# A change to a kernel

A Trainium2 kernel in raw Bass. Each change is traced through the code before it is run; then its result is given, and at the end why.

## The inputs

From the reference program:

~~~python
kernel_name = 'mk_vit_tower_cls_d2_tok_img512_r4_780754'
~~~

The reference program's inputs, by name, type and shape:

~~~text
x: float32 [16, 1, 128, 128]
cls_tok: float32 [1, 1, 128]
L0_tok_W1_w: float32 [128, 256]
L0_tok_W1_b: float32 [128]
L0_tok_W1_sw: float32 [128, 256]
L0_tok_W1_sb: float32 [128]
L0_tok_W2_w: float32 [128, 256]
L0_tok_W2_b: float32 [128]
L0_tok_W2_sw: float32 [128, 256]
L0_tok_W2_sb: float32 [128]
L0_tok_W3_w: float32 [128, 128]
L0_tok_W3_b: float32 [128]
L0_tok_eps_in1: float32 [256]
L0_tok_eps_out1: float32 [128]
L0_tok_eps_in2: float32 [256]
L0_tok_eps_out2: float32 [128]
L0_attn_w: float32 [511]
L0_attn_uv_w: float32 [128, 640]
L0_attn_o_w: float32 [256, 128]
L0_attn_gamma: float32 [2, 128]
L0_attn_beta: float32 [2, 128]
L0_attn_g: float32 []
L0_attn_res_scale: float32 [128]
L0_ffn_Wq: float32 [512, 128]
L0_ffn_bq: float32 [512]
L0_ffn_ln_g: float32 [64]
L0_ffn_ln_b: float32 [64]
L0_ffn_keys0: float32 [64, 32]
L0_ffn_keys1: float32 [64, 32]
L0_ffn_expert_down: float32 [4096, 128]
L0_ffn_expert_up: float32 [4096, 128]
L1_attn_Wq: float32 [128, 128]
L1_attn_Wk: float32 [128, 128]
L1_attn_Wv: float32 [128, 128]
L1_attn_Wo: float32 [128, 128]
L1_attn_W1: float32 [512, 128]
L1_attn_b1: float32 [512]
L1_attn_W2: float32 [128, 512]
L1_attn_b2: float32 [128]
L1_attn_g1: float32 [128]
L1_attn_be1: float32 [128]
L1_attn_g2: float32 [128]
L1_attn_be2: float32 [128]
L1_ffn_Wr: float32 [128, 8]
L1_ffn_br: float32 [8]
L1_ffn_W1: float32 [8, 128, 512]
L1_ffn_b1: float32 [8, 512]
L1_ffn_W2: float32 [8, 512, 128]
L1_ffn_b2: float32 [8, 128]
~~~

## The kernel

This version passes the check below. Parts that the changes do not touch are left out, as marked.

~~~python
from contextlib import ExitStack
import numpy as np
import concourse.bass as bass
from concourse import mybir
F32 = mybir.dt.float32
BF16 = mybir.dt.bfloat16
U32 = mybir.dt.uint32
F32R = mybir.dt.float32r
ALU = mybir.AluOpType
ACT = mybir.ActivationFunctionType
AX = mybir.AxisListType
P = 128
IMAGES = 16
PATCHES = 64
SEQ = PATCHES + 1
T = IMAGES * SEQ
Q = T // 4
HALF = 2 * Q
EIGHTH = Q // 2
NORMS = 320
CHUNK = IMAGES * PATCHES // 4
TILE = 104
NT = T // TILE
HEADS = 8
KEYS = 64
TOP = 16
LISTS = 2 * HEADS
DVE_A = 2
ACT_B = 7
ACT_EARLY = 5
DVE_B = 31
ROW_LEN = [TOP // (r + 1) for r in range(TOP)]
ROW_AT = [sum(ROW_LEN[:r]) for r in range(TOP)]
CAND = sum(ROW_LEN)
PAIR = 2 * CAND
PAIRS = HEADS // 2
QUAD = 4
GROUPS = TILE // QUAD
PER_BANK = 9
EA, EB = 4, 32
PARTS = 3
HD = 16
EXPERTS = 8
BIG = -1e30
ROUND = 12582912.0
COLS = {}
# ... lines 47 to 51 left out
NCOLS = sum(n for _, n in COLS.values())
LOADS = {
# ... lines 54 to 64 left out
def build(nc, I, y):
    with ExitStack() as ctx:
        start = {}
        def sb(name, shape, dt=F32):
            start[name] = -(-nc.sbuf_base // 32) * 32
            return ctx.enter_context(nc.sbuf_tensor(name, shape, dt))
        def rounded(name, place, at, *shape):
            return nc.alloc_sbuf_tensor_at(name, [P, *shape], F32R, offset=start[place] + 4 * at)
        def view(arena, at, *shape):
            n = int(np.prod(shape))
            names = " ".join("abcd"[:len(shape)])
            v = arena[:, at:at + n]
            if len(shape) == 1:
                return v
            return v.rearrange(f"p ({names}) -> p {names}", **dict(zip("abcd", shape)))
        sems = {}
        def sem(name):
            if name not in sems:
                sems[name] = ctx.enter_context(nc.semaphore(name))
            return sems[name]
        PS = ctx.enter_context(nc.psum_tensor("PS", [P, 8 * 512], F32))
        B = PS[:, :].rearrange("p (b n) -> p b n", b=8)
        L = {}
# ... lines 88 to 90 left out
        cols = L["cols"]
        def col(name, k=0):
            at = COLS[name][0] + k
            return cols[:, at:at + 1]
# ... lines 95 to 97 left out
        qln = view(arena1, 0, 4, T)
# ... lines 99 to 107 left out
        sq2 = view(arena2, 0, 4, T)
# ... lines 109 to 122 left out
        arena5 = sb("arena5", [P, IMAGES * HEADS * (HD + 1)])
# ... lines 124 to 144 left out
        inv = sb("inv", [P, Q])
# ... lines 146 to 207 left out
        def hold(eng, semaphore, value):
            eng.wait_ge(semaphore, value)
            eng.sem_inc(sem("held"), 1)
        def loaded(eng, name):
            eng.wait_ge(sem("in_" + group_of[name]), 16 * len(LOADS[group_of[name]]))
        def images(ap, n):
            return ap.rearrange("p (i s) -> p i s", i=n)
        def high_part(dve, out, x):
            return dve.tensor_copy(out, x)
        def halves(ap, hf):
            return ap[:, hf * HALF:(hf + 1) * HALF].rearrange("p (q n) -> p q n", q=2)
        def banks(first):
            return B[:, first:first + 2, 0:Q]
        def spread(pe, stat, x, at, n, bank):
            for q in range(4):
                last = pe.matmul(B[32 * q:32 * q + 32, bank, 0:n], L[stat][:, :], x[:, at + q * n:at + (q + 1) * n],
                                 start=True, stop=True)
            return last
        def gathered(pe, x, n, bank):
            for q in range(4):
                at = q * n % Q
                last = pe.matmul(B[:, bank + q * n // Q, at:at + n], L["back"][:, q, :], x, start=True, stop=True)
            return last
        def quarter(ap, c):
            return ap[:, c * Q:(c + 1) * Q]
        def ln_centre(pe, c, x):
            pe.matmul(B[:, 2 * c, 0:Q], L["centre"][:, :], quarter(x, c), start=True, stop=True) \
              .then_inc(sem("ln_centred"), 1)
        def ln_variance(pe, n, c):
            pe.wait_ge(sem("ln_squared"), 4 * n + c + 1)
            spread(pe, "mean", sq, c * Q, SEQ, 2 * c + 1).then_inc(sem("ln_variance"), 1)
        def ln_back(pe, n, c):
            pe.wait_ge(sem("ln_inverse"), 4 * n + c + 1)
            gathered(pe, inv[:, c * SEQ:(c + 1) * SEQ], SEQ, 2 * c + 1).then_inc(sem("ln_rstd"), 1)
        def ln_tensor(pe, n, x, ready, count):
            for c in range(4):
                pe.wait_ge(sem(ready), count(c))
                ln_centre(pe, c, x)
            for c in range(4):
                ln_variance(pe, n, c)
            for c in range(4):
                ln_back(pe, n, c)
        def ln_square(act, n, c):
            act.wait_ge(sem("ln_centred"), 4 * n + c + 1)
            act.activation(quarter(sq, c), B[:, 2 * c, 0:Q], ACT.Square).then_inc(sem("ln_squared"), 1)
        def ln_deviation(act, n, c):
            act.wait_ge(sem("ln_variance"), 4 * n + c + 1)
            act.activation(dev[:, c * SEQ:(c + 1) * SEQ], B[:, 2 * c + 1, 0:SEQ], ACT.Sqrt, bias=col("eps")) \
               .then_inc(sem("ln_std"), 1)
        def ln_scalar(act, n):
            warm(act, ACT.Sqrt, n)
            for c in range(4):
                ln_square(act, n, c)
            for c in range(4):
                ln_deviation(act, n, c)
        def ln_copy(dve, n, c, out):
            dve.wait_ge(sem("ln_squared"), 4 * n + c + 1)
            dve.tensor_copy(quarter(out, c), B[:, 2 * c, 0:Q]).then_inc(sem("ln_out"), 1)
        def ln_invert(dve, n, c):
            dve.wait_ge(sem("ln_std"), 4 * n + c + 1)
            dve.reciprocal(inv[:, c * SEQ:(c + 1) * SEQ], dev[:, c * SEQ:(c + 1) * SEQ]).then_inc(sem("ln_inverse"), 1)
        def ln_scale(dve, n, c, out):
            dve.wait_ge(sem("ln_rstd"), 4 * n + c + 1)
            dve.wait_ge(sem("ln_out"), 4 * n + c + 1)
            dve.tensor_tensor(quarter(out, c), quarter(out, c), B[:, 2 * c + 1, 0:Q], ALU.mult) \
               .then_inc(sem("ln_done"), 1)
        def ln_vector(dve, n, out):
            for c in range(4):
                ln_copy(dve, n, c, out)
            for c in range(4):
                ln_invert(dve, n, c)
            for c in range(4):
                ln_scale(dve, n, c, out)
        def warm(act, func, k):
            act.activation(warmed[:, k:k + 1], col("eps"), func)
        LN_GAU, LN_KEYS, LN_BLOCK, LN_POST1, LN_POST2, LN_MOE = range(6)
        @block.sync
        def _(sp):
            for name in group_of:
                if name == "mw1":
                    sp.wait_ge(sem("pk_scattered"), NT)
                sp.dma_start(L[name][tuple(slice(None) for _ in I[name].shape)], I[name]).then_inc(sem("in_" + group_of[name]), 16)
            sp.wait_ge(sem("out_ready"), 4)
            sp.dma_start(y, h[:, :]).then_inc(sem("out_stored"), 16)
            sp.wait_ge(sem("out_stored"), 16)
        @block.gpsimd
        def _(pool):
# ... lines 295 to 301 left out
            def onehot_weights(first=0):
                for a in range(first, EA):
                    last = pool.tensor_tensor(
                        aw[:, a].rearrange("p q c t -> p q (c t)"),
                        ah[:, a].rearrange("p c t -> p (c t)").unsqueeze(1).to_broadcast([PAIR, PARTS, PAIRS * TILE]),
                        xt[:, 0:PARTS * PAIRS, :].rearrange("p (q c) t -> p q (c t)", q=PARTS), ALU.mult)
                last.then_inc(sem("pk_aw"), 1)
            def scaled_values(i):
                hold(pool, sem("pk_index"), i + 1)
                pool.tensor_tensor(vi[:, 0], vi[:, 0], rn[:, bass.ds(i * LISTS, LISTS)].unsqueeze(2)
                                   .to_broadcast([TILE, LISTS, TOP]), ALU.mult).then_inc(sem("pk_values"), 1)
            def onehots(i):
                hold(pool, sem("pk_ab"), i * 3 + 3)
                for b in range(DVE_B, EB):
                    last = pool.tensor_scalar(bt[:, :, :, b, :], eb.rearrange("p (c j g) -> p c j g", c=PAIRS, j=QUAD),
                                              float(b), None, ALU.is_equal)
                last.then_inc(sem("pk_bt_pool"), 1)
            def weight_parts(i):
                parts = x4b[:, :, :].rearrange("p k (h c) -> p k h c", h=HEADS)
                hold(pool, sem("pk_sum"), i * 2 + 2)
                pool.tensor_tensor(wn[:, :, :], wu[:, :, :], wr[:, :].unsqueeze(2).to_broadcast([TILE, HEADS, CAND]),
                                   ALU.mult).then_inc(sem("pk_weights"), 1)
                hold(pool, sem("pk_part0"), i + 1)
                pool.tensor_tensor(rem[:, :, :], wn[:, :, :], parts[:, 0], ALU.subtract).then_inc(sem("pk_rem"), 1)
                hold(pool, sem("pk_part1"), i + 1)
                pool.tensor_tensor(parts[:, 2], rem[:, :, :], parts[:, 1], ALU.subtract).then_inc(sem("pk_part2"), 1)
            def pool_tile(i, prev):
                scaled_values(i)
                if prev:
                    pool.wait_ge(sem("pk_ah"), i)
                    onehot_weights()
                    onehots(i - 1)
                weight_parts(i)
# ... lines 335 to 339 left out
            onehot_weights(DVE_A)
            def rotated(hf):
                for k, out in ((0, qr), (1, kr1)):
                    pool.wait_ge(sem("rot_parts"), 4 * hf + 2 * k + 2)
                    pool.tensor_tensor(out[:, hf * HALF:(hf + 1) * HALF], rot[:, k, 0], rot[:, k, 1], ALU.add) \
                        .then_inc(sem("rot_done"), 1)
            def head_keys(i, u):
                pool.tensor_copy(qb[:, u, :], qr[:, bass.ds(i * SEQ, SEQ)]).then_inc(sem("at_operands"), 1)
                pool.tensor_tensor(
                    km[:, u, :, :], kr1[:, bass.ds(i * SEQ, SEQ)].unsqueeze(1).to_broadcast([P, HEADS, SEQ]),
                    L["headmask"][:, :].unsqueeze(2).to_broadcast([P, HEADS, SEQ]), ALU.mult) \
                    .then_inc(sem("at_operands"), 1)
# ... lines 352 to 380 left out
        def _(act):
# ... lines 382 to 390 left out
            for c in range(4):
                act.wait_ge(sem("tok_linear"), 2 * c + 2)
                act.activation(gexp[:, c, :], B[:, c, 0:CHUNK], ACT.Exp, bias=bn[:, 0:1]).then_inc(sem("tok_exp"), 1)
            ln_scalar(act, LN_GAU)
            for c in range(4):
                act.wait_ge(sem("ln_done"), 4 * LN_GAU + c + 1)
                act.activation(quarter(sq, c), quarter(xn, c), ACT.Square).then_inc(sem("l2_squared"), 1)
            for c in range(4):
                act.wait_ge(sem("l2_sum"), c + 1)
# ... lines 400 to 415 left out
            def gau_relu(c):
                act.wait_ge(sem("gau_biased"), c + 1)
                act.activation(relu[:, c % 2], biased[:, c % 2], ACT.Relu, scale=float(1.0 / np.sqrt(np.float32(P)))) \
                   .then_inc(sem("gau_relu"), 1)
            for c in range(0, 4, 2):
                gau_silu(c)
                gau_silu(c + 1)
                gau_relu(c)
                gau_relu(c + 1)
            ln_scalar(act, LN_KEYS)
            def queries(i):
                act.activation(qt[:, :, :], qln[:, :, bass.ds(i * TILE, TILE)], ACT.Copy).then_inc(sem("pk_qt"), 1)
            def squares(m):
                act.wait_ge(sem("q_centred"), m + 1)
                act.activation(halves(sq, m % 2), banks(2 * (m % 2)), ACT.Square, bias=bqc[:, m // 2:m // 2 + 1]) \
                   .then_inc(sem("q_squared"), 1)
            def deviation(m):
                act.wait_ge(sem("q_variance"), m + 1)
                act.activation(dev[:, m % 2 * EIGHTH:(m % 2 + 1) * EIGHTH], B[:, 4 + 2 * (m % 2), 0:EIGHTH], ACT.Sqrt, bias=col("eps")) \
                   .then_inc(sem("q_std"), 1)
            def affine(m):
                hf = m % 2
                act.wait_ge(sem("q_z"), m + 1)
                for out, func in ((qln, ACT.Identity), (sq2, ACT.Square)):
                    act.activation(out[:, m // 2, hf * HALF:(hf + 1) * HALF], z[:, hf, :], func,
                                   bias=col("lnb"), scale=col("lng")).then_inc(sem("q_ln"), 1)
            squares(0)
            deviation(0)
            for m in range(8):
                if m + 1 < 8:
                    squares(m + 1)
                if m:
                    affine(m - 1)
                if m + 1 < 8:
                    deviation(m + 1)
            act.wait_ge(sem("q_ln"), 14)
            queries(0)
            affine(7)
            def scores_out(i):
                act.wait_ge(sem("pk_scores"), i + 1)
                act.activation(s1[:, :, :].rearrange("p l e -> p (l e)"), PS[0:TILE, 0:LISTS * KEYS], ACT.Copy) \
                   .then_inc(sem("pk_s1"), 1)
            def indices_out(i):
                act.wait_ge(sem("pk_index"), i + 1)
                act.activation(vi[:, 1].rearrange("p l r -> p (l r)"), iu[:, :, :].rearrange("p l r -> p (l r)"),
                               ACT.Copy).then_inc(sem("pk_indices"), 1)
            def transposed_out(i):
                for k in range(2):
                    act.wait_ge(sem("pk_turned"), i * 2 + k + 1)
                    act.activation(xt[:, 8 * k:8 * k + 8, :].rearrange("p k t -> p (k t)"),
                                   PS[0:PAIR, (2 + k) * 512:(3 + k) * 512].bitcast(BF16)[:, 0:8 * TILE], ACT.Copy) \
                       .then_inc(sem("pk_xt"), 1)
            def softmax_terms(i):
                act.wait_ge(sem("pk_mneg"), i + 1)
                for k in range(HEADS):
                    last = act.activation(ex[:, k, :], cc[:, k, :], ACT.Exp, bias=mneg[:, k:k + 1])
                last.then_inc(sem("pk_exp"), 1)
                act.wait_ge(sem("pk_m"), i * 3 + 3)
                for k in range(HEADS):
                    last = act.activation(me[:, k, :], mm[:, k, :], ACT.Exp, bias=mneg[:, k:k + 1],
                                          accum_out=wz[:, k:k + 1])
                last.then_inc(sem("pk_total"), 1)
            def expert_out(i):
                act.wait_ge(sem("pk_cand"), i * 7 + 7)
                act.activation(x4b[:, PARTS, :], cc[:, HEADS:, :].rearrange("p h c -> p (h c)"), ACT.Copy) \
                   .then_inc(sem("pk_expert"), 1)
            def weight_parts(i):
                act.wait_ge(sem("pk_weights"), i + 1)
                act.activation(x4b[:, 0, :], wn[:, :, :].rearrange("p h c -> p (h c)"), ACT.Copy) \
                   .then_inc(sem("pk_part0"), 1)
                act.wait_ge(sem("pk_rem"), i + 1)
                act.activation(x4b[:, 1, :], rem[:, :, :].rearrange("p h c -> p (h c)"), ACT.Copy) \
                   .then_inc(sem("pk_part1"), 1)
            def b_onehots(i, first, end):
                act.wait_ge(sem("pk_ab"), i * 3 + 3)
                at = COLS["minus"][0]
                for b in range(first, end):
                    last = act.activation(far[:, b, :], eb[:, :], ACT.Abs, bias=cols[0:PAIR, at + b:at + b + 1])
                last.then_inc(sem("pk_far"), 1)
                act.wait_ge(sem("pk_far"), i * 2 + (1 if first == 0 else 2))
                for b in range(first, end):
                    last = act.activation(bt[:, :, :, b, :], far[:, b, :].rearrange("p (c j g) -> p c j g", c=PAIRS, j=QUAD),
                                          ACT.Relu, scale=-1.0, bias=1.0)
                last.then_inc(sem("pk_bt_act"), 1)
            def act_tile(i, prev, more):
                if not prev:
                    indices_out(i)
                if more:
                    act.wait_ge(sem("pk_scores"), i + 1)
                    queries(i + 1)
                if prev:
                    transposed_out(i - 1)
                if more:
                    act.wait_ge(sem("pk_lists"), i + 1)
                    scores_out(i + 1)
                if prev:
                    indices_out(i)
                    b_onehots(i - 1, 0, ACT_EARLY)
                softmax_terms(i)
                if prev:
                    b_onehots(i - 1, ACT_EARLY, ACT_B)
                expert_out(i)
                weight_parts(i)
            scores_out(0)
            act.wait_ge(sem("q_norm2"), 8)
            n = NT // 2 * LISTS
            for hf in range(2):
                act.activation(qn[:, hf * n:(hf + 1) * n], B[0:TILE, 7 - 2 * hf, NORMS:NORMS + n], ACT.Sqrt) \
                   .then_inc(sem("q_norm"), 1)
            for t in range(NT):
                act.wait_ge(sem("pk_inner"), t + 1)
                for j in range(QUAD):
                    r = slice(EB * j, EB * (j + 1))
                    src = B[r, 4 + t % 4, 0:EA * TILE].rearrange("p (a j g) -> p a j g", a=EA, j=QUAD)[:, :, j, :]
                    last = act.activation(gelu[r, :, t * GROUPS:(t + 1) * GROUPS], src, ACT.Gelu)
                last.then_inc(sem("pk_gelu"), 1)
            warm(act, ACT.Exp, 0)
            act_tile(0, False, True)
            with act.Fori(1, NT - 1) as i:
                act_tile(i, True, True)
            act_tile(NT - 1, True, False)
            transposed_out(NT - 1)
            b_onehots(NT - 1, 0, ACT_EARLY)
            warm(act, ACT.Sqrt, LN_BLOCK)
            for c in range(2):
                ln_square(act, LN_BLOCK, c)
            for c in range(2):
                ln_deviation(act, LN_BLOCK, c)
            for c in range(2, 4):
                ln_square(act, LN_BLOCK, c)
            for c in range(2, 4):
                ln_deviation(act, LN_BLOCK, c)
            for g in range(4):
                act.wait_ge(sem("at_v"), g + 1)
                act.activation(vaug[:, 4 * g:4 * g + 4, :, 0:HD],
# ... lines 551 to 554 left out
            def exps(i, u):
                act.wait_ge(sem("at_dif"), i + 1)
                act.activation(pe_[:, u, :, :], sd[:, u, :, :], ACT.Exp, scale=float(HD) ** -0.5) \
                   .then_inc(sem("at_exp"), 1)
            def probs_out(i, u):
                act.wait_ge(sem("at_turned"), i + 1)
                act.activation(pt[:, u, :, :].rearrange("p (b h) n -> p b (h n)", b=2),
                               B[0:SEQ, 4:6, 0:4 * SEQ], ACT.Copy).then_inc(sem("at_pt"), 1)
            def context_out(i):
                act.wait_ge(sem("at_cturned"), i + 1)
                act.activation(ct[:, bass.ds(i * SEQ, SEQ)], B[:, 7, 0:SEQ], ACT.Copy).then_inc(sem("at_ct"), 1)
# ... lines 566 to 577 left out
            for c in range(4):
                act.wait_ge(sem("ln_done"), 4 * LN_POST1 + c + 1)
                act.activation(quarter(x4, c), quarter(x2, c), ACT.Identity, bias=col("be1"), scale=col("g1")) \
                   .then_inc(sem("post1"), 1)
            for hf in range(2):
                for k in range(4):
                    act.wait_ge(sem("ff_up"), 4 * hf + k + 1)
                    act.activation(hid[:, k, :].rearrange("p (q n) -> p q n", q=2), banks(2 * (k % 2)), ACT.Relu,
                                   bias=col("b1", k)).then_inc(sem("ff_hid"), 1)
            ln_scalar(act, LN_POST2)
            for c in range(4):
                act.wait_ge(sem("ln_done"), 4 * LN_POST2 + c + 1)
                act.activation(quarter(x4, c), quarter(x2, c), ACT.Identity, bias=col("be2"), scale=col("g2")) \
                   .then_inc(sem("post2"), 1)
            ln_scalar(act, LN_MOE)
# ... lines 593 to 595 left out
            for k in range(2):
                act.wait_ge(sem("moe_turned"), k + 1)
                act.activation(mt[:, k * HALF:(k + 1) * HALF],
                               B[0:PARTS * EXPERTS, 6 + k, 0:Q].bitcast(BF16), ACT.Copy).then_inc(sem("moe_mt"), 1)
            act.sem_inc(sem("moe_mb"), 2)
            with act.Fori(0, 4) as c:
                for e in range(EXPERTS):
                    act.wait_ge(sem("moe_down"), c * 8 + e + 1)
                    for k in range(4):
                        act.wait_ge(sem("moe_up"), c * 32 + 4 * e + k + 1)
                        act.activation(mhid[:, e % 2, k, :], B[:, k, 0:Q], ACT.Relu, bias=col("mb1", 4 * e + k)) \
                           .then_inc(sem("moe_hid"), 1)
                    act.wait_ge(sem("moe_tmp"), c * 8 + e + 1)
# ... lines 609 to 611 left out
        def _(pe):
# ... lines 613 to 639 left out
            for c in range(4):
                pe.wait_ge(sem("l2_steps"), 2 * c + 2)
                gathered(pe, inv[:, c * SEQ:(c + 1) * SEQ], SEQ, 2 * c + 1).then_inc(sem("l2_inverse"), 1)
            def gau_in(c):
                k = 4 * (c % 2)
# ... lines 645 to 659 left out
            def gau_scores(c):
                k = 4 * (c % 2)
                pe.wait_ge(sem("gau_qk"), 2 * c + 2)
                for m in range(4):
                    last = pe.matmul(B[0:SEQ, k + 2, m * SEQ:(m + 1) * SEQ], kg[:, c % 2, m * SEQ:(m + 1) * SEQ],
                                     qg[:, c % 2, m * SEQ:(m + 1) * SEQ], start=True, stop=True)
                last.then_inc(sem("gau_scores"), 1)
            def gau_mix(c):
                u, k = c % 2, 4 * (c % 2)
                pe.wait_ge(sem("gau_kernel"), c + 1)
                pe.wait_ge(sem("gau_vtok"), 2 * c + 2)
                for blk in range(2):
                    for m in range(4):
                        last = pe.matmul(B[:, k + (1, 3)[blk], m * SEQ:(m + 1) * SEQ],
                                         vtok[:, u, m, blk * P:(blk + 1) * P], kern[:, u, m, :], start=True, stop=True)
                    last.then_inc(sem("gau_mixed"), 1)
            def gau_project(c):
                u, k = c % 2, 4 * (c % 2)
                pe.wait_ge(sem("gau_uo"), 2 * c + 2)
                for blk in range(2):
                    last = pe.matmul(B[:, k + 2, 0:Q], L["ow"][:, blk, :], uo[:, u, blk, :],
                                     start=(blk == 0), stop=(blk == 1))
                last.then_inc(sem("gau_out"), 1)
# ... lines 683 to 695 left out
            loaded(pe, "mean64")
            def q_centre(m):
                if m >= 2:
                    pe.wait_ge(sem("q_shifted"), m - 1)
                for q in range(2):
                    at = (2 * (m % 2) + q) * Q
                    last = pe.matmul(B[:, 2 * (m % 2) + q, 0:Q], wqc[:, m // 2, :], x2[:, at:at + Q],
                                     start=True, stop=True)
                last.then_inc(sem("q_centred"), 1)
            def q_variance(m):
                pe.wait_ge(sem("q_squared"), m + 1)
                if m >= 2:
                    pe.wait_ge(sem("q_z"), m - 1)
                spread(pe, "mean64", sq, m % 2 * HALF, EIGHTH, 4 + 2 * (m % 2)).then_inc(sem("q_variance"), 1)
            loaded(pe, "blk32")
            def q_norms(m):
                pe.wait_ge(sem("q_ln"), 2 * m + 2)
                k, hf = m // 2, m % 2
                for t in range(NT // 2):
                    at = NORMS + t * LISTS + 4 * k
                    token = hf * HALF + t * TILE
                    last = pe.matmul(B[0:TILE, 7 - 2 * hf, at:at + 4], sq2[:, k, token:token + TILE],
                                     L["blk32"][:, :], start=True, stop=True)
                last.then_inc(sem("q_norm2"), 1)
            pe.wait_ge(sem("ln_done"), 4 * LN_KEYS + 2)
            q_centre(0)
            pe.wait_ge(sem("ln_done"), 4 * LN_KEYS + 4)
            q_centre(1)
            q_variance(0)
            for m in range(8):
                if m + 1 < 8:
                    q_variance(m + 1)
                if 2 <= m < 7:
                    q_norms(m - 2)
                if m + 2 < 8:
                    q_centre(m + 2)
                pe.wait_ge(sem("q_inverse"), m + 1)
                gathered(pe, inv[:, m % 2 * EIGHTH:(m % 2 + 1) * EIGHTH], EIGHTH, 4 + 2 * (m % 2)).then_inc(sem("q_rstd"), 1)
            def pk_scores(i):
                pe.wait_ge(sem("pk_qt"), i + 1)
                for k in range(PAIRS):
                    last = pe.matmul(PS[0:TILE, k * 256:(k + 1) * 256], qt[:, k, :], kbd[:, :], start=True, stop=True)
                last.then_inc(sem("pk_scores"), 1)
            def pk_turn(i):
                pe.wait_ge(sem("pk_part2"), i + 1)
                pe.wait_ge(sem("pk_expert"), i + 1)
                for k in range((PARTS + 1) * PAIRS):
                    bank = PS[0:PAIR, (2 + k // 8) * 512:(3 + k // 8) * 512].bitcast(BF16)
                    arr, pr = k // PAIRS, k % PAIRS
                    last = pe.transpose(bank[:, (k % 8) * TILE:(k % 8 + 1) * TILE],
                                        x4b[:, arr, pr * PAIR:(pr + 1) * PAIR], L["identb"][0:TILE, 0:TILE])
                    if k % 8 == 7:
                        last.then_inc(sem("pk_turned"), 1)
            def pk_scatter(i, last_tile=False):
                pe.wait_ge(sem("pk_bt"), i + 1)
                pe.wait_ge(sem("pk_bt_pool"), i + 1)
# ... lines 752 to 761 left out
            def pk_up(i):
                pe.wait_ge(sem("pk_wg"), i * 4 + 4)
                pe.wait_ge(sem("pk_h"), i + 1)
                for a in range(EA):
                    for q in range(PARTS):
                        last = pe.matmul(B[:, 4, 0:TILE], L["up"][:, a, :], wg[:, :, 0:GROUPS, a, q],
                                         start=(a == 0 and q == 0), stop=(a == EA - 1 and q == PARTS - 1))
                last.then_inc(sem("pk_out"), 1)
            def pe_tile(i, prev, more):
                if prev:
                    pk_turn(i - 1)
                if more:
                    pe.wait_ge(sem("pk_s1"), i + 1)
                    pk_scores(i + 1)
                if prev == 2:
                    pk_up(i - 2)
                if prev:
                    pk_scatter(i - 1)
            pe.wait_ge(sem("kbd_ready"), 5)
            loaded(pe, "identb")
            loaded(pe, "up")
            pk_scores(0)
            for m in (5, 6, 7):
                pe.wait_ge(sem("q_z"), min(m + 2, 8))
                q_norms(m)
            loaded(pe, "down")
            pe.wait_ge(sem("q_norm"), 2)
            for t in range(NT):
                if t >= 4:
                    pe.wait_ge(sem("pk_gelu"), t - 3)
                for a in range(EA):
                    last = pe.matmul(B[:, 4 + t % 4, a * TILE:(a + 1) * TILE], L["down"][:, a, :],
                                     x2[:, t * TILE:(t + 1) * TILE], start=True, stop=True)
                last.then_inc(sem("pk_inner"), 1)
            pe_tile(0, 0, True)
            pe.wait_ge(sem("pk_gelu"), NT)
            pe_tile(1, 1, True)
            with pe.Fori(2, NT - 1) as i:
                pe_tile(i, 2, True)
            pe_tile(NT - 1, 2, False)
            pk_turn(NT - 1)
            pe.wait_ge(sem("pk_h"), NT // 2 + 1)
            ln_centre(pe, 0, h)
# ... lines 805 to 821 left out
            pe.wait_ge(sem("ln_done"), 4 * LN_BLOCK + 2)
            for hf in range(2):
                for k in range(4):
                    if hf:
                        pe.wait_ge(sem("rot_parts"), k + 1)
                    elif k == 2:
                        pe.wait_ge(sem("ln_done"), 4 * LN_BLOCK + 4)
                    for q in range(2):
                        at = (2 * hf + q) * Q
                        last = pe.matmul(B[:, 2 * k + q, 0:Q], L["qkv"][:, k, :], x2[:, at:at + Q],
                                         start=True, stop=True)
# ... lines 833 to 840 left out
            def at_scores(i, u):
                pe.wait_ge(sem("at_operands"), i * 2 + 2)
                for b in range(2):
                    last = pe.matmul(B[0:SEQ, 2 * u + b, 0:4 * SEQ], qb[:, u, :],
                                     km[:, u, 4 * b:4 * b + 4, :].rearrange("p h n -> p (h n)"), start=True, stop=True)
                last.then_inc(sem("at_scores"), 1)
            def at_turn(i, u):
                pe.wait_ge(sem("at_exp"), i + 1)
                for hh in range(HEADS):
                    last = pe.transpose(B[0:SEQ, 4 + hh // 4, (hh % 4) * SEQ:(hh % 4 + 1) * SEQ], pe_[:, u, hh, :],
                                        L["ident"][0:SEQ, 0:SEQ])
                last.then_inc(sem("at_turned"), 1)
            def at_context(i, u):
                pe.wait_ge(sem("at_pt"), i + 1)
                for hh in range(HEADS):
                    last = pe.matmul(B[0:SEQ, 6, hh * (HD + 1):(hh + 1) * (HD + 1)], pt[:, u, hh, :],
                                     vaug[:, bass.ds(i, 1), hh, :].rearrange("p i d -> p (i d)"),
                                     start=True, stop=True)
                last.then_inc(sem("at_context"), 1)
            def at_cturn(i, u):
                pe.wait_ge(sem("at_cn"), i + 1)
                pe.wait_ge(sem("at_ct"), i + 1)
                pe.transpose(B[:, 7, 0:SEQ], cn[:, u, :, :].rearrange("p h d -> p (h d)"), L["ident"][0:SEQ, 0:SEQ]) \
                  .then_inc(sem("at_cturned"), 1)
            def at_step(i, u):
                pe.wait_ge(sem("at_dif"), i)
                at_scores(i + 1, 1 - u)
                at_cturn(i - 2, u)
                at_context(i - 1, 1 - u)
                at_turn(i, u)
# ... lines 871 to 896 left out
            loaded(pe, "w2")
            for hf in range(2):
                pe.wait_ge(sem("post1"), 2 * hf + 2)
                for k in range(4):
                    if 4 * hf + k >= 2:
                        pe.wait_ge(sem("ff_hid"), 4 * hf + k - 1)
                    for q in range(2):
                        at = (2 * hf + q) * Q
                        last = pe.matmul(B[:, 2 * (k % 2) + q, 0:Q], L["w1"][:, k, :], x4[:, at:at + Q],
                                         start=True, stop=True)
                    last.then_inc(sem("ff_up"), 1)
                pe.wait_ge(sem("ff_hid"), 4 * hf + 4)
                pe.wait_ge(sem("ln_done"), 4 * LN_POST1 + 4)
                for q in range(2):
# ... lines 911 to 922 left out
            def split_products(out, pairs, first=True, last=True):
                for n, (w, x) in enumerate(pairs):
                    made = pe.matmul(out, w, x, start=first and n == 0,
                                     stop=last and n == len(pairs) - 1)
                return made
            def moe_up(c, e, at):
                for k in range(4):
                    pe.wait_ge(sem("moe_hid"), c * 32 + 4 * e + k + 1)
                    wh, wl = w1h[:, e, k * P:(k + 1) * P], w1l[:, e, k * P:(k + 1) * P]
                    split_products(B[:, k, 0:Q], ((wh, xh[:, at]), (wl, xh[:, at]), (wh, xl[:, at]))) \
                        .then_inc(sem("moe_up"), 1)
# ... lines 934 to 947 left out
            def moe_down(c, e):
                n, u, out = c * 8 + e, e % 2, B[:, 4 + e % 2, 0:Q]
                pe.wait_ge(sem("moe_split"), n * 3 + 2)
                pe.wait_ge(sem("moe_tmp"), n + 1)
                split_products(out, [(w[:, e, k, :], mhh[:, u, k, :]) for k in range(4) for w in (w2h, w2l)],
                               last=False)
                pe.wait_ge(sem("moe_split"), n * 3 + 3)
                split_products(out, [(w2h[:, e, k, :], mhl[:, u, k, :]) for k in range(2)], first=False, last=False)
                pe.wait_ge(sem("moe_hl_pool"), n + 1)
                split_products(out, [(w2h[:, e, k, :], mhl[:, u, k, :]) for k in range(2, 4)], first=False) \
                    .then_inc(sem("moe_down"), 1)
            def moe_quarter(c, last_quarter):
                for e in range(EXPERTS):
                    hold(pe, sem("moe_mb"), c * 8 + e + 1)
                    pe.matmul(B[:, 6 + e % 2, 0:Q], L["selm"][:, e, :], mt[:, bass.ds(c * Q, Q)],
                              start=True, stop=True).then_inc(sem("moe_mask"), 1)
                    if e + 1 < EXPERTS:
                        moe_up(c, e + 1, bass.ds(c * Q, Q))
                    elif not last_quarter:
                        moe_up(c + 1, 0, bass.ds(c * Q + Q, Q))
                    moe_down(c, e)
# ... lines 969 to 972 left out
        def _(dve):
# ... lines 974 to 977 left out
            for br in range(2):
                dve.scalar_tensor_tensor(bn[:, br:br + 1], col(("w1sb", "w2sb")[br]), noise[:, 4 + br:5 + br],
                                         col(("w1b", "w2b")[br]), ALU.mult, ALU.add).then_inc(sem("tok_weight_steps"), 1)
            loaded(dve, "tokw")
            for br in range(2):
# ... lines 983 to 998 left out
            hv = h[:, :].rearrange("p (i s) -> p i s", i=IMAGES)
            dve.tensor_copy(hv[:, :, 0:1], col("cls").unsqueeze(1).to_broadcast([P, IMAGES, 1])) \
               .then_inc(sem("tok_h"), 1)
            dve.wait_ge(sem("key_norm"), 1)
# ... lines 1003 to 1010 left out
            def tok_ratio(c):
                dve.wait_ge(sem("tok_exp"), c + 1)
                dve.tensor_scalar(gcap[:, c, :], gexp[:, c, :], float(np.exp(20.0)), None, ALU.min) \
                   .then_inc(sem("tok_num"), 1)
                dve.wait_ge(sem("tok_num"), 3 * c + 1)
                dve.scalar_tensor_tensor(gnum[:, c, :], gcap[:, c, :], 2.0, gcap[:, c, :], ALU.add, ALU.mult) \
                   .then_inc(sem("tok_num"), 1)
                dve.wait_ge(sem("tok_num"), 3 * c + 2)
                dve.tensor_scalar(gden[:, c, :], gnum[:, c, :], 2.0, None, ALU.add).then_inc(sem("tok_num"), 1)
                dve.wait_ge(sem("tok_num"), 3 * c + 3)
                dve.reciprocal(grec[:, c, :], gden[:, c, :]).then_inc(sem("tok_rec"), 1)
            def tok_product(c):
                dve.wait_ge(sem("tok_tanh"), c + 1)
                dve.scalar_tensor_tensor(gmul[:, c, :], B[:, c, 0:CHUNK], bn[:, 0:1], gact[:, c, :],
                                         ALU.add, ALU.mult).then_inc(sem("tok_mish"), 1)
                dve.wait_ge(sem("tok_mish"), c + 1)
                dve.scalar_tensor_tensor(prod[:, c, :], B[:, c, CHUNK:2 * CHUNK], bn[:, 1:2], gmul[:, c, :],
                                         ALU.add, ALU.mult).then_inc(sem("tok_prod"), 1)
            def tok_tokens(c):
                dve.wait_ge(sem("tok_third"), c + 1)
                dve.scalar_tensor_tensor(
                    hv[:, 4 * c:4 * c + 4, 1:SEQ], B[:, 4 + c % 2, 0:CHUNK].rearrange("p (i s) -> p i s", i=4),
                    col("w3b"), L["pos"][:, :].unsqueeze(1).to_broadcast([P, 4, PATCHES]), ALU.add, ALU.add) \
                    .then_inc(sem("tok_h"), 1)
            tok_ratio(0)
# ... lines 1036 to 1053 left out
            for c in range(4):
# ... lines 1055 to 1057 left out
                dve.wait_ge(sem("l2_steps"), 2 * c + 1)
                dve.reciprocal(inv[:, at], dev[:, at]).then_inc(sem("l2_steps"), 1)
            for c in range(4):
                dve.wait_ge(sem("l2_inverse"), c + 1)
                dve.scalar_tensor_tensor(quarter(x2, c), quarter(xn, c), col("g"), B[:, 2 * c + 1, 0:Q],
                                         ALU.mult, ALU.mult).then_inc(sem("l2_done"), 1)
            loaded(dve, "relpos")
            def gau_qk(c):
                u = c % 2
                dve.wait_ge(sem("gau_base"), c + 1)
                for k, out in enumerate((qg, kg)):
                    dve.tensor_scalar(out[:, u, :], base[:, u, :], col("gamma", k), col("beta", k), ALU.mult, ALU.add) \
                       .then_inc(sem("gau_qk"), 1)
            def gau_bias(c):
                dve.wait_ge(sem("gau_scores"), c + 1)
                dve.tensor_tensor(biased[:, c % 2], B[0:SEQ, 4 * (c % 2) + 2, 0:Q].rearrange("p (i s) -> p i s", i=4),
                                  L["relpos"][:, :].unsqueeze(1).to_broadcast([SEQ, 4, SEQ]), ALU.add) \
                   .then_inc(sem("gau_biased"), 1)
            def gau_gate(c):
                u, k = c % 2, 4 * (c % 2)
                for blk in range(2):
                    dve.wait_ge(sem("gau_mixed"), 2 * c + blk + 1)
                    dve.tensor_tensor(uo[:, u, blk, :], B[:, k + (1, 3)[blk], 0:Q], ug[:, u, blk, :], ALU.mult) \
                       .then_inc(sem("gau_uo"), 1)
            def gau_add(c):
                u, at = c % 2, c * Q
                dve.wait_ge(sem("gau_out"), c + 1)
                dve.scalar_tensor_tensor(gres[:, u, :], xn[:, at:at + Q], col("res"), B[:, 4 * u + 2, 0:Q],
                                         ALU.mult, ALU.add).then_inc(sem("gau_h"), 1)
                dve.wait_ge(sem("gau_h"), 2 * c + 1)
                dve.tensor_tensor(h[:, at:at + Q], h[:, at:at + Q], gres[:, u, :], ALU.add).then_inc(sem("gau_h"), 1)
# ... lines 1089 to 1094 left out
                gau_gate(c + 1)
                gau_add(c)
                gau_add(c + 1)
            ln_vector(dve, LN_KEYS, x2)
            def q_shift(m):
                dve.wait_ge(sem("q_squared"), m + 1)
                if m >= 2:
                    dve.wait_ge(sem("q_ln"), 2 * (m - 2) + 2)
                dve.tensor_scalar(halves(z.rearrange("p f n -> p (f n)"), m % 2), banks(2 * (m % 2)),
                                  bqc[:, m // 2:m // 2 + 1], None, ALU.add).then_inc(sem("q_shifted"), 1)
            def q_invert(m):
                dve.wait_ge(sem("q_std"), m + 1)
                at = slice(m % 2 * EIGHTH, (m % 2 + 1) * EIGHTH)
                dve.reciprocal(inv[:, at], dev[:, at]).then_inc(sem("q_inverse"), 1)
            q_shift(0)
            q_invert(0)
            for m in range(8):
                if m + 1 < 8:
                    q_shift(m + 1)
                dve.wait_ge(sem("q_rstd"), m + 1)
                zz = halves(z.rearrange("p f n -> p (f n)"), m % 2)
                dve.tensor_tensor(zz, zz, banks(4 + 2 * (m % 2)), ALU.mult).then_inc(sem("q_z"), 1)
                if m + 1 < 8:
                    q_invert(m + 1)
            vals = vi[:, 0]
            def top8(i):
                hold(dve, sem("pk_s1"), i + 1)
                for l in range(LISTS):
                    last = dve.max(vals[:, l, 0:8], s1[:, l, :])
                last.then_inc(sem("pk_top8"), 1)
            def top8_index(i):
                hold(dve, sem("pk_top8"), i * 2 + 1)
                for l in range(LISTS):
                    dve.max_index(iu[:, l, 0:8], vals[:, l, 0:8], s1[:, l, :])
                    last = dve.match_replace(s2[:, l, :], vals[:, l, 0:8], s1[:, l, :], BIG)
                last.then_inc(sem("pk_lists"), 1)
            def next8(i):
                hold(dve, sem("pk_lists"), i + 1)
                for l in range(LISTS):
                    last = dve.max(vals[:, l, 8:16], s2[:, l, :])
                last.then_inc(sem("pk_top8"), 1)
            def next8_index(i):
                hold(dve, sem("pk_top8"), i * 2 + 2)
                for l in range(LISTS):
                    last = dve.max_index(iu[:, l, 8:16], vals[:, l, 8:16], s2[:, l, :])
                last.then_inc(sem("pk_index"), 1)
# ... lines 1141 to 1158 left out
            def b_onehots(first, end):
                for b in range(first, end):
                    last = dve.tensor_scalar(bt[:, :, :, b, :], eb.rearrange("p (c j g) -> p c j g", c=PAIRS, j=QUAD),
                                             float(b), None, ALU.is_equal)
                return last
            def candidates(i, prev):
                v = vi[:, :, :, :].rearrange("p k (h l) r -> p (k h) l r", l=2)
                first, second = v[:, :, 0, :], v[:, :, 1, :]
# ... lines 1167 to 1177 left out
                dve.tensor_tensor(cc[:, :, ROW_AT[8]:CAND], first[:, :, 8:16],
                                  second[:, :, 0:1].to_broadcast([TILE, LISTS, 8]), ALU.add) \
                   .then_inc(sem("pk_cand"), 1)
                if prev:
                    b_onehots(DVE_B - 9, DVE_B - 8)
                hold(dve, sem("pk_cand"), i * 7 + 7)
                for k in range(HEADS):
                    last = dve.max(mm[:, k, 0:8], cc[:, k, :])
                last.then_inc(sem("pk_m"), 1)
                if prev:
                    b_onehots(DVE_B - 8, DVE_B - 7)
                hold(dve, sem("pk_m"), i * 3 + 1)
# ... lines 1190 to 1192 left out
                last.then_inc(sem("pk_m"), 1)
                if prev:
                    b_onehots(DVE_B - 7, DVE_B - 6)
                hold(dve, sem("pk_m"), i * 3 + 2)
                for k in range(HEADS):
                    last = dve.max(mm[:, k, 8:16], c2[:, k, :])
                last.then_inc(sem("pk_m"), 1)
                if prev:
                    b_onehots(DVE_B - 6, DVE_B - 5)
                hold(dve, sem("pk_m"), i * 3 + 3)
                for k in range(HEADS):
                    last = dve.match_replace(c2[:, k, :], mm[:, k, 8:16], c2[:, k, :], BIG)
                last.then_inc(sem("pk_taken"), 1)
                if prev:
                    b_onehots(DVE_B - 5, DVE_B).then_inc(sem("pk_bt"), 1)
            def weights(i):
                dve.wait_ge(sem("pk_exp"), i + 1)
                dve.wait_ge(sem("pk_taken"), i + 1)
                dve.scalar_tensor_tensor(wu[:, :, :], c2[:, :, :], 0.1 * BIG, ex[:, :, :], ALU.is_lt, ALU.mult) \
                   .then_inc(sem("pk_sum"), 1)
                dve.wait_ge(sem("pk_total"), i + 1)
                dve.reciprocal(wr[:, :], wz[:, :]).then_inc(sem("pk_sum"), 1)
            def activate_weights(i, j):
                dve.wait_ge(sem("pk_scattered"), i + 1)
                r = slice(EB * j, EB * (j + 1))
                own = B[r, 5:8, 0:PER_BANK * 48].rearrange("p k (g t n) -> p k g t n", g=PER_BANK, t=QUAD)[:, :, :, j, :]
                dve.tensor_tensor(
                    wg[r, j, :, :, :].rearrange("p (k g) a q -> p k g a q", k=3),
                    own.rearrange("p k g (a q) -> p k g a q", a=EA),
                    gelu[r, :, bass.ds(i * GROUPS, 3 * PER_BANK)].rearrange("p a (k g) -> p k g a", k=3).unsqueeze(4)
                    .to_broadcast([EB, 3, PER_BANK, EA, PARTS]), ALU.mult).then_inc(sem("pk_wg"), 1)
            def add_experts(i):
                dve.wait_ge(sem("pk_out"), i + 1)
                at = bass.ds(i * TILE, TILE)
                dve.tensor_tensor(h[:, at], h[:, at], B[:, 4, 0:TILE], ALU.add).then_inc(sem("pk_h"), 1)
            def dve_tile(i, prev):
                top8(i)
                if prev == 0:
                    dve.wait_ge(sem("q_norm"), 2)
                    dve.tensor_scalar(qnc[:, :], qn[:, :], 1e-12, None, ALU.max).then_inc(sem("q_inorm"), 1)
                    dve.wait_ge(sem("q_inorm"), 1)
                    dve.reciprocal(rn[:, :], qnc[:, :]).then_inc(sem("q_inorm"), 1)
                top8_index(i)
                if prev == 2:
                    activate_weights(i - 2, 0)
                next8(i)
                if prev == 2:
                    activate_weights(i - 2, 1)
                next8_index(i)
                if prev:
                    expert_digits(i - 1, prev == 2)
                    b_onehots(ACT_B, DVE_B - 9)
# ... lines 1245 to 1285 left out
            for hf in range(2):
                for k in range(4):
                    dve.wait_ge(sem("rot_linear"), 4 * hf + k + 1)
                    if hf and k % 2 == 0:
                        dve.wait_ge(sem("rot_done"), k // 2 + 1)
# ... lines 1291 to 1294 left out
            def at_shift(i, u):
                dve.wait_ge(sem("at_scores"), i + 1)
                sc = B[0:SEQ, 2 * u:2 * u + 2, 0:4 * SEQ].rearrange("p b (h n) -> p b h n", h=4)
                dve.tensor_reduce(mx[:, u, :].rearrange("p (b h) -> p b h", b=2), sc, AX.X, ALU.max) \
                   .then_inc(sem("at_max"), 1)
                dve.wait_ge(sem("at_max"), i + 1)
                dve.tensor_tensor(sd[:, u, :, :].rearrange("p (b h) n -> p b h n", b=2), sc,
                                  mx[:, u, :].rearrange("p (b h) -> p b h", b=2).unsqueeze(3)
                                  .to_broadcast([SEQ, 2, 4, SEQ]), ALU.subtract).then_inc(sem("at_dif"), 1)
            def at_normalise(i, u):
                cx = B[0:SEQ, 6, 0:HEADS * (HD + 1)].rearrange("p (h d) -> p h d", h=HEADS)
                dve.wait_ge(sem("at_context"), i + 1)
                dve.reciprocal(rs[:, u, :], cx[:, :, HD]).then_inc(sem("at_rs"), 1)
                dve.wait_ge(sem("at_rs"), i + 1)
                dve.tensor_tensor(cn[:, u, :, :], cx[:, :, 0:HD],
                                  rs[:, u, :].unsqueeze(2).to_broadcast([SEQ, HEADS, HD]),
                                  ALU.mult).then_inc(sem("at_cn"), 1)
# ... lines 1312 to 1331 left out
            for hf in range(2):
                dve.wait_ge(sem("ff_down"), hf + 1)
                dve.scalar_tensor_tensor(halves(xn, hf), banks(4 + 2 * hf), col("b2"), halves(x4, hf),
                                         ALU.add, ALU.add).then_inc(sem("ff_res"), 1)
# ... lines 1336 to 1382 left out
            def split_hidden(c, e):
                n, u = c * 8 + e, e % 2
                for k in range(2):
                    dve.wait_ge(sem("moe_hid"), n * 4 + 2 * k + 6)
                    high_part(dve, mhh[:, u, 2 * k:2 * k + 2, :], mhid[:, u, 2 * k:2 * k + 2, :]) \
                        .then_inc(sem("moe_split"), 1)
                dve.wait_ge(sem("moe_split"), n * 3 + 1)
                dve.tensor_tensor(mhl[:, u, 0:2, :], mhid[:, u, 0:2, :], mhh[:, u, 0:2, :], ALU.subtract).then_inc(sem("moe_split"), 1)
# ... lines 1391 to 1405 left out
            def experts_of_quarter(c, last_quarter):
                for e in range(EXPERTS):
                    if e + 1 < EXPERTS:
                        split_hidden(c, e + 1)
                    elif not last_quarter:
                        split_hidden(c + 1, 0)
                    accumulate(c, e)
                dve.wait_ge(sem("moe_acc"), c * 8 + 8)
                at = bass.ds(c * Q, Q)
                dve.tensor_tensor(h[:, at], h[:, at], macc[:, :], ALU.add).then_inc(sem("out_ready"), 1)
                dve.wait_ge(sem("out_ready"), c + 1)
# ... lines 1417 to 1419 left out
def layouts(x, cls_tok, **w):
# ... lines 1421 to 1463 left out
    out["down"] = np.tile(a["L0_ffn_expert_down"][:P].T.reshape(P, EA, 1, EB), (1, 1, QUAD, 1)).reshape(P, EA, P)
    out["identb"] = np.eye(P, dtype=mybir.dt.np(BF16))
    out["up"] = np.tile(a["L0_ffn_expert_up"][:P].reshape(EA, EB, P).transpose(1, 0, 2), (QUAD, 1, 1))
# ... lines 1467 to 1469 left out
    inv = (1.0 / (f(10000.0) ** (np.arange(0, HD, 2, dtype=f) / f(HD)))).astype(f)
# ... lines 1471 to 1481 left out
    part = np.tile(np.eye(EXPERTS, dtype=mybir.dt.np(BF16)), (PARTS, 1))
# ... lines 1483 to 1486 left out
def kernel(**inputs):
# ... lines 1488 to 1491 left out
    for name, v in layouts(**inputs).items():
        v = np.ascontiguousarray(v)
        arrays["in_" + name + "_dram"] = v
        aps[name] = nc.dram_tensor("in_" + name + "_dram", v.shape, mybir.dt.from_np(v.dtype), kind="ExternalInput").ap()
    y = nc.dram_tensor("out_dram", (P, T), F32, kind="ExternalOutput").ap()
# ... lines 1497 to 1500 left out
~~~

## The check

Each version is built for the chip and then run in the instruction-level simulator with its race detector on. The run must end, and the outputs must be finite and agree with the reference within bounds. A version can fail by a data race, a semaphore race, a deadlock, NaN or inf, wrong values, a read of memory that it has not written, or a refusal by the build. The simulator fills memory that was never written with NaN and refuses most reads of bytes that still belong to an earlier tile.

## Change 1, to the kernel above

~~~diff
--- before.py
+++ after.py
@@ -433,24 +433,26 @@
                 act.wait_ge(sem("q_variance"), m + 1)
                 act.activation(dev[:, m % 2 * EIGHTH:(m % 2 + 1) * EIGHTH], B[:, 4 + 2 * (m % 2), 0:EIGHTH], ACT.Sqrt, bias=col("eps")) \
                    .then_inc(sem("q_std"), 1)
-            def affine(m):
+            def affine(m, out, func):
                 hf = m % 2
                 act.wait_ge(sem("q_z"), m + 1)
-                for out, func in ((qln, ACT.Identity), (sq2, ACT.Square)):
-                    act.activation(out[:, m // 2, hf * HALF:(hf + 1) * HALF], z[:, hf, :], func,
-                                   bias=col("lnb"), scale=col("lng")).then_inc(sem("q_ln"), 1)
+                act.activation(out[:, m // 2, hf * HALF:(hf + 1) * HALF], z[:, hf, :], func,
+                               bias=col("lnb"), scale=col("lng")).then_inc(sem("q_ln"), 1)
             squares(0)
             deviation(0)
             for m in range(8):
                 if m + 1 < 8:
                     squares(m + 1)
                 if m:
-                    affine(m - 1)
+                    affine(m - 1, qln, ACT.Identity)
                 if m + 1 < 8:
                     deviation(m + 1)
+                if m:
+                    affine(m - 1, sq2, ACT.Square)
             act.wait_ge(sem("q_ln"), 14)
             queries(0)
-            affine(7)
+            affine(7, qln, ACT.Identity)
+            affine(7, sq2, ACT.Square)
             def scores_out(i):
                 act.wait_ge(sem("pk_scores"), i + 1)
                 act.activation(s1[:, :, :].rearrange("p l e -> p (l e)"), PS[0:TILE, 0:LISTS * KEYS], ACT.Copy) \
@@ -723,14 +725,14 @@
             q_centre(1)
             q_variance(0)
             for m in range(8):
+                pe.wait_ge(sem("q_inverse"), m + 1)
+                gathered(pe, inv[:, m % 2 * EIGHTH:(m % 2 + 1) * EIGHTH], EIGHTH, 4 + 2 * (m % 2)).then_inc(sem("q_rstd"), 1)
                 if m + 1 < 8:
                     q_variance(m + 1)
+                if m + 2 < 8:
+                    q_centre(m + 2)
                 if 2 <= m < 7:
                     q_norms(m - 2)
-                if m + 2 < 8:
-                    q_centre(m + 2)
-                pe.wait_ge(sem("q_inverse"), m + 1)
-                gathered(pe, inv[:, m % 2 * EIGHTH:(m % 2 + 1) * EIGHTH], EIGHTH, 4 + 2 * (m % 2)).then_inc(sem("q_rstd"), 1)
             def pk_scores(i):
                 pe.wait_ge(sem("pk_qt"), i + 1)
                 for k in range(PAIRS):
@@ -1110,12 +1112,12 @@
             q_invert(0)
             for m in range(8):
                 if m + 1 < 8:
-                    q_shift(m + 1)
+                    q_invert(m + 1)
                 dve.wait_ge(sem("q_rstd"), m + 1)
                 zz = halves(z.rearrange("p f n -> p (f n)"), m % 2)
                 dve.tensor_tensor(zz, zz, banks(4 + 2 * (m % 2)), ALU.mult).then_inc(sem("q_z"), 1)
                 if m + 1 < 8:
-                    q_invert(m + 1)
+                    q_shift(m + 1)
             vals = vi[:, 0]
             def top8(i):
                 hold(dve, sem("pk_s1"), i + 1)
~~~

### Trace

1. The diff, hunk by hunk.
 - ACT: `affine` is split into one call per output. Trip m now runs `squares(m+1)`, `affine(m-1, qln)`, `deviation(m+1)`, `affine(m-1, sq2)`. Touches `z`, `qln`, `sq2`, `dev`, `q_ln`.
 - PE: trip m now runs `gathered(m)`, `q_variance(m+1)`, `q_centre(m+2)`, `q_norms(m-2)`. Touches banks 0 to 7, `inv`, `sq`, `q_rstd`, `q_variance`, `q_centred`, `q_norm2`.
 - DVE: `q_invert(m+1)` and `q_shift(m+1)` swap places around the multiply. Touches `inv`, `dev`, `z`, banks 0 to 7, `q_inverse`, `q_z`, `q_shifted`.

2. Does the new order deadlock?
 - Trip 0: DVE has done `q_shift(0)` and `q_invert(0)`, so q_inverse=1. PE runs `gathered(0)` (q_rstd=1), then `q_variance(1)` on q_squared>=2, which `squares(1)` gives. ACT's `deviation(1)` makes q_std=2. DVE inverts 1, multiplies (q_z=1) and shifts 1 (q_shifted=2). `q_centre(2)` needs q_shifted>=1.
 - Trip 1: q_inverse>=2 holds. `q_variance(2)` needs q_squared>=3 and q_z>=1. `squares(2)` needs q_centred>=3, which `q_centre(2)` in trip 0 gives. `q_shift(2)` needs q_ln>=2, from both halves of `affine(0)`.
 - Trip 4: `q_variance(5)` needs q_z>=4, from DVE trip 3. `q_centre(6)` needs q_shifted>=5, from `q_shift(4)` at the end of DVE trip 3. `q_norms(2)` needs q_ln>=6, from ACT trip 3.
 - Trip 7: `gathered(7)` needs q_inverse>=8, from DVE trip 6. `affine(6)` brings q_ln to 14, then `queries(0)` and `affine(7)` run. There is no cycle.

3. PSUM banks 4 to 7. EIGHTH is 130 and Q is 260, so `gathered(m)` fills columns 0:260 of banks 4,5 (m even) or 6,7 (m odd).
 - It overwrites the variance that `deviation(m)` reads. It waits q_inverse>=m+1, and `q_invert(m)` waited q_std>=m+1, so that read is over.
 - `q_norms(m-2)` writes bank 7 for even m and bank 5 for odd m, columns 320:400. Could DVE still be reading that bank? The last reader is multiply m-1. PE has passed `pe.wait_ge(sem("q_z"), m - 1)` inside `q_variance(m+1)`, which there means q_z>=m. Multiply m uses the other bank pair. Closed.
 - `q_variance(m+2)` needs q_z>=m+1, so multiply m has released its pair.
 - Each product here is a complete start/stop group, so clearing written-bits loses no sum. The Trainium skill's PSUM page says that `first_mm` clears bits and not data, so the norms survive later gathers.

4. Banks 0 to 3. `q_centre(m+2)` waits q_shifted>=m+1, which is `q_shift(m)`, and that waited `q_squared` m+1. Both readers are done. `pk_scores(0)` overwrites banks 0,1 after `queries(0)`, hence after q_z>=7, whose multiply 6 follows `q_shift(6)` on DVE; the count of `q_shifted` needed by later centres stops at 6. That last link leans on DVE queue order alone.

5. `sq`, `dev` and `inv`.
 - `squares(m+2)` follows `deviation(m+1)`, which waited q_variance>=m+2, so the read of that `sq` half is over.
 - `deviation(m+2)` overwrites a `dev` half read by `q_invert(m)`. Its variance product follows PE's wait for q_inverse>=m+2. Closed.
 - `q_invert(m+2)` overwrites an `inv` half read by `gathered(m)`. DVE passed q_rstd>=m+1 in trip m. Closed, although the invert now stands earlier.

6. `z`, write after read. `q_shift(m+2)` waits `q_ln` at 2m+2, both affine outputs of m. Splitting `affine` keeps the counts: after the `sq2` call of m, q_ln=2m+2. Closed.

7. `z`, read after write, both on DVE. `q_shift(m)` writes half m%2, and `dve.tensor_tensor(zz, zz, banks(4 + 2 * (m % 2)), ALU.mult)` reads it. What orders them?
 - Before the change the order was `q_shift(m)`, multiply m-1, `q_invert(m)`, `q_shift(m+1)`, wait q_rstd>=m+1, multiply m. The wait traces through `gathered(m)` and q_inverse>=m+1 to `q_invert(m)`, which came after the shift in the queue. The round trip through PE covered the shift.
 - Now, for m=1: `q_invert(1)`, multiply 0, `q_shift(1)`, `q_invert(2)`, wait q_rstd>=2, multiply 1. The wait traces to `gathered(1)` and `q_invert(1)`, which stands before `q_shift(1)`. It says nothing of the shift.

8. Does another wait cover it? `q_invert(2)` waits q_std>=3. That comes from `deviation(2)`, whose variance product waits q_squared>=3 and q_z>=1. `squares(2)` waits q_centred>=3, and `q_centre(2)` waited only q_shifted>=1, which is `q_shift(0)`. ACT's `affine(0, qln)`, ahead of `deviation(2)`, waits q_z>=1, multiply 0. None includes `q_shift(1)`. The q_shifted>=2 wait sits in `q_centre(3)`, after `gathered(1)` and `q_variance(2)` on PE. So shift 1 and multiply 1 have no semaphore path.

9. Trip 0 is still covered, since `q_shift(0)` precedes `q_invert(0)`. Trips 1 to 7 are all exposed: for m=7, `q_shift(7)` ends trip 6, `q_invert(8)` does not exist, and q_rstd>=8 comes from `q_invert(7)`, before the shift. There shift and multiply are adjacent.

10. Does queue order on DVE suffice? The Trainium skill's VectorE page says that the drain does not make a same-engine read-after-write safe and that a semaphore removes the hazard; it measured that one intervening DVE op removes it too. For m=1 to 6 `q_invert(m+1)` intervenes, so silicon might survive those, but for m=7 nothing does. The kernel elsewhere waits on its own semaphore for such a pair, for example `dve.wait_ge(sem("at_max"), i + 1)`, and `hold(dve, sem("pk_m"), i * 3 + 1)` even with `b_onehots` between.

11. Weighing. Liveness, banks, `sq`, `dev`, `inv` and the `q_ln` counts hold. The single fault is the unordered write and read of `z` by `q_shift(m)` and multiply m, first at m=1 and bare at m=7. It does not depend on schedule, since the path is simply missing. No operand or shape changed that the build could refuse. The forecast is a data race report on `z`. The remaining doubt is whether the detector accepts DVE queue order.

Verdict before the run: it fails with a data race (chance of passing: 12 in 100).

### Result

The version failed with a data race.

~~~text
RaceCondition: Single-core race (core 0)
READ(arena5) without proper synchronization with prior op WRITE(arena5) which is DVE instruction #124, but this READ is only synchronized with DVE instructions through #123.
Prior Instruction I-3779 : DVE TensorScalarPtr wait:S[q_squared]>=2 out=[dt.float32@arena5_set+520:[[2176, 128], [1, 520]]] in=[dt.float32@PS_set+1024:[[4096, 128], [512, 2], [1, 260]], dt.float32@bqc_set:[[4, 128], [1, 1]]] op0=AluOpType.add reverse0=False op1=AluOpType.bypass reverse1=False apply_transpose=False is_tensor_scalar_addr=False is_scalar_tensor_tensor=False is_tensor_tensor_scan=False negate_second_output=False  update:S[q_shifted]++1
Current Instruction I-3783 : DVE TensorTensor wait:S[q_rstd]>=2 out=[dt.float32@arena5_set+520:[[2176, 128], [1, 520]]] in=[dt.float32@arena5_set+520:[[2176, 128], [1, 520]], dt.float32@PS_set+3072:[[4096, 128], [512, 2], [1, 260]]] op=AluOpType.mult  update:S[q_z]++1
~~~

## Trying a fix

Steps 7 and 8 found this fault: the write of arena5 at +520 is `q_shift(1)`, DVE #124, raising `q_shifted`; the read is multiply 1, whose `q_rstd` wait reaches only DVE #123. A wait for `q_shifted` at m + 1 supplies the missing order for every m.

~~~diff
--- before.py
+++ after.py
@@ -1115,4 +1115,5 @@
                     q_invert(m + 1)
                 dve.wait_ge(sem("q_rstd"), m + 1)
+                dve.wait_ge(sem("q_shifted"), m + 1)
                 zz = halves(z.rearrange("p f n -> p (f n)"), m % 2)
                 dve.tensor_tensor(zz, zz, banks(4 + 2 * (m % 2)), ALU.mult).then_inc(sem("q_z"), 1)
~~~

Before multiply m, DVE has issued shifts 0 to m, so `q_shifted` reaches exactly m + 1 without help from a later instruction and the wait cannot deadlock. It also puts a wait for `q_shift(m)` ahead of multiply m, which raises `q_z`. The reordered banks, `sq`, `dev`, `inv` and `q_ln` counts recount clean. What remains is a second race in lines left out or in a later phase. Chance of passing: 93 in 100.

The patched version passed the check.

The run confirms that the added wait closes the race; the patched version was not run on a chip. The patch cures the fault and keeps every reordering, at the cost of holding multiply m for `q_shift(m)`, redundant at m=0. "whose `q_rstd` wait reaches only DVE #123" is off: that wait reaches `q_invert(1)`, and #123, likely multiply 0, comes through `q_invert(2)`'s wait. Waiting for `q_shifted` before `gathered(m)` is another place, untested.

## Why change 1 failed

The rule comes from the message: a read of what an earlier DVE instruction wrote needs synchronization even on DVE itself. Before the change `q_shift(m)` stood ahead of `q_invert(m)`, so the round trip through `q_inverse`, `gathered(m)` and back to DVE implied that the shift had finished.

On a chip the case is unclear. The VectorE page says the drain does not make such a read safe, but that one intervening DVE op removed the measured staleness. `q_invert(2)` intervenes here; nothing does at m=7 (not run).

The trace in hindsight. The forecast of a data race was right. Steps 7 and 8 decided it and hold. The result settles step 11's doubt: the detector does not accept DVE queue order for this pair. Step 4 left `pk_scores(0)` against `q_shift(6)` leaning "on DVE queue order alone". The message's "through #123" suggests that a wait on multiply 6 covers earlier DVE instructions, so that is likely ordered; the patched version also waits for `q_shifted`>=7 before multiply 6. Exposure at m=2 to 7, step 9, follows from the code, but the failing run stopped at m=1.

To carry over. When DVE instructions are reordered around a cross-engine round trip, retrace which earlier DVE instruction the returning wait reaches. A producer moved behind the instruction that starts the trip is no longer covered by it; unless another wait or an explicit drain already covers the producer, one must be added on the way to its DVE reader, for example a wait on the producer's own semaphore.
